# A change to a kernel

A Trainium2 kernel in raw Bass. Each change is traced through the code before it is run; then its result is given, and at the end why.

## The inputs

From the reference program:

~~~python
kernel_name = 'mk_adaln_d1_jaxref_r8_5c7f53'
~~~

The reference program's inputs, by name, type and shape:

~~~text
L0_attn_x: float32 [2, 1024, 128]
L0_attn_q_w: float32 [128, 128]
L0_attn_q_b: float32 [128]
L0_attn_k_w: float32 [128, 128]
L0_attn_k_b: float32 [128]
L0_attn_v_w: float32 [128, 128]
L0_attn_v_b: float32 [128]
L0_attn_o_w: float32 [128, 128]
L0_attn_o_b: float32 [128]
L0_ffn_gate_w: float32 [128, 8]
L0_ffn_w1: float32 [8, 128, 256]
L0_ffn_b1: float32 [8, 256]
L0_ffn_w2: float32 [8, 256, 128]
L0_ffn_b2: float32 [8, 128]
L0_ffn_ln_g: float32 [8, 128]
L0_ffn_ln_b: float32 [8, 128]
L0_c: float32 [2, 128]
L0_wmod: float32 [128, 768]
~~~

## The kernel

This version passes the check below. Parts that the changes do not touch are left out, as marked.

~~~python
import numpy as np
import concourse.bass as bass
from concourse import mybir
from contextlib import ExitStack
BATCH, SEQ, D = 2, 1024, 128
HEADS, DH, WINDOW = 16, 8, 32
EXPERTS, FF = 8, 256
P = 128
STEP = 256
TILES = STEP // P
STEPS = BATCH * SEQ // STEP
PER_BATCH = SEQ // STEP
BLK = WINDOW
KEYS = 2 * BLK
NBLK = STEP // BLK
GROUPS, HG = 4, 4
GC = HG * DH
QUARTERS = GROUPS
PAIRS = NBLK // 2
UNITS = NBLK
ROW = BLK + SEQ
CH = FF // P
HALF = EXPERTS // 2
VP = DH + 1
LN1_EPS, LN2_EPS, FFN_EPS = 1e-5, 1e-5, 1e-6
def build(nc, t, out):
# ... lines 27 to 32 left out
    with ctx:
        def sb(name, shape, dt=fp32):
            return ctx.enter_context(nc.sbuf_tensor(name, shape, dt))
        def sem(name):
            return ctx.enter_context(nc.semaphore(name))
        X = sb("x_tokens", [P, STEPS * TILES, D])
# ... lines 39 to 43 left out
        packs, part = {}, {}
        for name, (parts, rows) in PACKS.items():
# ... lines 46 to 56 left out
        cT, w_mod, ident, b_qk, w_qk = part["cT"], part["w_mod"], part["ident"], part["b_qk"], part["w_qk"]
        w_v, headmask, b_v, w_o = part["w_v"], part["headmask"], part["b_v"], part["w_o"]
        rep, maskf = part["rep"], part["masks"]
        center, iota, w_gate, b1 = part["center"], part["iota"], part["w_gate"], part["b1"]
        b_o = sb("b_o", [P, D])
# ... lines 62 to 71 left out
        ln_g = sb("ln_g", [P, EXPERTS, D])
        ln_b = sb("ln_b", [EXPERTS, D])
        center_r = sb("center_r", [P, D], f32r)
        rep16 = sb("rep16", [P, P], bf16)
        mask16 = sb("mask16", [P, 2, KEYS], bf16)
        ones = sb("ones", [2, P])
        one = sb("one", [P, 1])
        idle = sb("idle", [P, 512], bf16)
# ... lines 80 to 82 left out
        silu = sb("silu", [P, BATCH])
        silu_den = sb("silu_den", [P, BATCH])
        modT = sb("modT", [P, 4, BATCH])
        gates = sb("gates", [P, BATCH, 2, D])
        gate_sign = sb("gate_sign", [P, BATCH, 2, D])
        w_oG = sb("w_oG", [P, BATCH, D])
        b_oG = sb("b_oG", [P, BATCH, D])
        ln_gG = sb("ln_gG", [P, BATCH, EXPERTS, D])
        ln_bG = sb("ln_bG", [EXPERTS, BATCH, D])
# ... lines 92 to 99 left out
        xn2 = sb("xn2", [P, TILES, D])
        hT = sb("hT", [P, BATCH, ROW])
        kT = sb("kT", [P, BATCH, ROW])
        q_st = sb("q_st", [P, NBLK, HG, BLK])
        v_bd = sb("v_bd", [P, 2, PAIRS, HEADS, 2, VP])
        smax = sb("smax", [P, 2, UNITS])
        sdif = sb("sdif", [P, QUARTERS, UNITS * KEYS])
        prob = sb("prob", [P, QUARTERS, UNITS * KEYS])
        probT = sb("probT", [P, 2, PAIRS * P])
        rden = sb("rden", [P, NBLK * GROUPS])
        attn = sb("attn", [P, NBLK * GROUPS, DH])
        attnT = sb("attnT", [P, STEP])
        h2T = sb("h2T", [P, STEP])
        h2_hi = sb("h2_hi", [P, 2, STEP], f32r)
        h2_lo = sb("h2_lo", [P, 2, STEP], f32r)
        gsc = sb("gsc", [P, TILES, EXPERTS])
# ... lines 116 to 122 left out
        wsel = sb("wsel", [P, TILES, 2, EXPERTS])
        wexp = sb("wexp", [P, TILES, EXPERTS])
        wexpT = sb("wexpT", [EXPERTS, STEP])
        hid = sb("hid", [P, EXPERTS, CH, STEP])
        zsq = sb("zsq", [P, 2, HALF * D])
        zss = sb("zss", [P, 2, HALF])
        zvar = sb("zvar", [P, 2, HALF])
        zrstd = sb("zrstd", [P, 2, HALF])
        zcoef = sb("zcoef", [P, 2, HALF])
        ypart = sb("ypart", [P, TILES, EXPERTS, D])
# ... lines 133 to 143 stand in the diff
        b2_moved = sem("b2_moved")
        set_pool, set_act, set_pe = sem("set_pool"), sem("set_act"), sem("set_pe")
        set_vec, set_b2, set_att, silu_s = sem("set_vec"), sem("set_b2"), sem("set_att"), sem("silu_s")
        w1_hi_s, w1_lo_s, w2_s, lng_s, gates_s = sem("w1_hi_s"), sem("w1_lo_s"), sem("w2_s"), sem("lng_s"), sem("gates_s")
        v_front, v_att, v_ffn = sem("v_front"), sem("v_att"), sem("v_ffn")
        p_front, p_att, p_ffn = sem("p_front"), sem("p_att"), sem("p_ffn")
        stats1, rstd1_s, xn1_s, xT_s = sem("stats1"), sem("rstd1_s"), sem("xn1_s"), sem("xT_s")
        hT_s, k_proj, k_ready = sem("hT_s"), sem("k_proj"), sem("k_ready")
        q_proj, q_ready, v_proj, v_ready = sem("q_proj"), sem("q_ready"), sem("v_proj"), sem("v_ready")
        scored, shifted, exped = sem("scored"), sem("shifted"), sem("exped")
# ... lines 154 to 160 stand in the diff
        ss_s, coef_s, u_done, y_s = sem("ss_s"), sem("coef_s"), sem("u_done"), sem("y_s")
        stored, b_o_s, xb_s = sem("stored"), sem("b_o_s"), sem("xb_s")
        bias_o, bias_o_s = sem("bias_o"), sem("bias_o_s")
        ss_act = sem("ss_act")
        y_last = sem("y_last")
        w2_mean_s = sem("w2_mean_s")
        mask_s, set_idle = sem("mask_s"), sem("set_idle")
        block = ctx.enter_context(nc.Block())
# ... lines 169 to 175 stand in the diff
            return ap.rearrange("p (u k) -> p u k", k=KEYS)
        def steps(front, body):
            front(0)
            for i in range(STEPS + 1):
                body(i, i < STEPS, i > 0, i + 1 < STEPS)
        class Chain:
            def __init__(self, eng, s):
                self.eng, self.s, self.n = eng, s, 0
            def link(self, ins):
                self.n += 1
                ins.then_inc(self.s, 1)
                self.eng.wait_ge(self.s, self.n)
# ... lines 188 to 194 left out
        def _(sp):
# ... lines 196 to 203 left out
            sp.dma_start(b_o[:, :], t["b_o"].partition_broadcast(P)).then_inc(loaded_bo, 16)
            load_pack("ffn", loaded_ffn)
            for dst, name in F_LOADS:
                sp.dma_start(whole(dst), t[name]).then_inc(loaded_f, 16)
            sp.dma_start(ln_g[:, :, :], t["ln_g"].rearrange("e d -> (e d)").partition_broadcast(P)
                         .rearrange("p (e d) -> p e d", e=EXPERTS)).then_inc(loaded_f, 16)
# ... lines 210 to 213 left out
            for f in range(STEPS):
                sp.wait_ge(y_s, f + 1)
                if f == STEPS - 1:
                    sp.wait_ge(y_last, 1)
                sp.dma_start(out_view[:, TILES * f:TILES * (f + 1), :], yout[:, :, :]).then_inc(stored, 16)
            sp.wait_ge(stored, 16 * STEPS)
        @block.gpsimd
        def _(pool):
            g = nc.gpsimd
            cn, ca, cf = Chain(pool, p_front), Chain(pool, p_att), Chain(pool, p_ffn)
# ... lines 224 to 230 left out
            for half in range(2):
                rows = slice(half * KEYS, (half + 1) * KEYS)
                g.memset(v_bd[rows, :, :, :, half, DH:VP].rearrange("p a b h v -> p (a b h) v"), 1.0).then_inc(set_pool, 1)
# ... lines 234 to 238 left out
            def add_b_o(n):
# ... lines 240 to 242 left out
                xs = X[:, TILES * n:TILES * (n + 1), :]
                g.tensor_tensor(xs, xs, bc(b_oG[:, n // PER_BATCH, :], 1, TILES), ALU.add).then_inc(xb_s, 1)
            def coefficients(f, q):
# ... lines 246 to 256 left out
                if 4 * f + q - 1 > 0:
                    pool.wait_ge(u_done, 4 * f + q - 1)
                g.tensor_tensor(zcoef[:, b, :], zrstd[:, b, :], wexp[:, tt, half * HALF:(half + 1) * HALF],
                                ALU.mult).then_inc(coef_s, 1)
            def add_experts(f, q):
                half, tt = q // 2, q % 2
                at = half * HALF
                pool.wait_ge(u_done, 4 * f + q + 1)
# ... lines 265 to 267 left out
                if half == 1:
                    cf.link(g.tensor_tensor(ypart[:, tt, 0, :], ypart[:, tt, 0, :], ypart[:, tt, at, :], ALU.add))
                    pool.wait_ge(lnb_out, f + 1)
# ... lines 271 to 291 left out
            def gated_ln(b):
# ... lines 293 to 295 left out
                g.tensor_tensor(ln_bG[:, b, :], ln_b[:, :], gates[0:EXPERTS, b, 1, :], ALU.mult).then_inc(lng_s, 1)
            def front(n):
                rstd_front(n)
            def body(i, att, ffn, nxt):
# ... lines 300 to 306 left out
                if ffn:
# ... lines 308 to 312 left out
                if nxt:
                    add_b_o(n)
                if ffn and att:
# ... lines 316 to 321 left out
                if ffn:
# ... lines 323 to 325 left out
                if ffn:
                    coefficients(f, 3)
                if ffn and att:
                    add_experts(f, 2)
                    add_experts(f, 3)
                if i == STEPS:
# ... lines 332 to 335 left out
        def _(act):
# ... lines 337 to 339 left out
            a.activation(silu_den[:, :], cT[:, :], ACT.Exp, scale=-1.0).then_inc(set_act, 1)
            def take_hT(n):
                act.wait_ge(xT_s, n + 1)
                b, at = here(n)
                a.activation(hT[:, b, at + BLK:at + BLK + STEP], U[0][:, 0:STEP], ACT.Identity, bias=modT[:, 0, b:b + 1],
                             scale=modT[:, 1, b:b + 1]).then_inc(hT_s, 1)
            def take_k(n):
                act.wait_ge(k_proj, n + 1)
                b, at = here(n)
                a.activation(kT[:, b, at + BLK:at + BLK + STEP], U[1][:, 0:STEP], ACT.Identity,
                             bias=b_qk[:, 1:2]).then_inc(k_ready, 1)
            def take_v(n):
# ... lines 352 to 356 left out
                for half in range(2):
                    rows = slice(half * KEYS, (half + 1) * KEYS)
                    last = a.activation(v_bd[rows, n % 2, :, :, half, 0:DH].rearrange("p b h d -> p (b h) d"),
                                        U[1][rows, :].rearrange("p (m d) -> p m d", d=DH), ACT.Copy)
                last.then_inc(v_ready, 1)
            def exp(i, s):
                act.wait_ge(shifted, 4 * i + s + 1)
                if 4 * i + s - 3 > 0:
                    act.wait_ge(p_turned, 4 * i + s - 3)
                a.activation(prob[:, s, :], sdif[:, s, :], ACT.Exp, scale=float(DH) ** -0.5).then_inc(exped, 1)
            def take_probT(i, s):
# ... lines 368 to 374 stand in the diff
                    act.wait_ge(ss_s, 2 * f)
                a.activation(zsq[:, q % 2, :], z_bank(f, q)[:, :], ACT.Square).then_inc(sq_s, 1)
            def exp_weight(f):
                act.wait_ge(gdif_s, f + 1)
                a.activation(gexp[:, :], gdif[:, :], ACT.Exp).then_inc(gexp_s, 1)
            def square_sum(f, q):
# ... lines 381 to 383 left out
                for e in range(HALF):
# ... lines 385 to 389 left out
            def gelu(i, e):
# ... lines 391 to 394 left out
                for c in range(CH):
                    last = a.activation(hid[:, e, c, :], U[(e + 1) % 2][:, c * STEP:(c + 1) * STEP], ACT.Gelu,
                                        bias=b1[:, e, c:c + 1])
                last.then_inc(gelu_s, 1)
            def front(n):
                act.wait_ge(set_att, 1)
                take_hT(n)
# ... lines 402 to 404 left out
                a.activation(ones_r[:, :], ones[:, :], ACT.Copy)
                a.activation(center_r[:, :], center[:, :], ACT.Copy)
                act.wait_ge(loaded_f, ALL_F)
                a.activation(w1_hi[:, :, :, :], w1[:, :, :, :], ACT.Copy).then_inc(w1_hi_s, 1)
            def body(i, att, ffn, nxt):
                n, f = i + 1, i - 1
                if ffn:
                    exp_weight(f)
                if i == STEPS:
                    square_sum(f, 0)
                    square_sum(f, 1)
                    square_sum(f, 2)
                    square_sum(f, 3)
# ... lines 418 to 440 stand in the diff
                    square_sum(f, 2)
                if att:
                    gelu_table()
                if ffn and att:
# ... lines 445 to 456 left out
        def _(dve):
            v = nc.vector
            pre = Chain(dve, set_vec)
            cn, ca, cf = Chain(dve, v_front), Chain(dve, v_att), Chain(dve, v_ffn)
            def split(hi, lo, src):
                pre.link(v.tensor_copy(hi, src))
                return v.tensor_tensor(lo, src, hi.bitcast(fp32), ALU.subtract)
            def norm_stats(chain, at, mv):
                for tt in range(TILES):
                    last = v.bn_stats(stats[:, tt, :], X[:, at + tt, :])
                chain.link(last)
# ... lines 468 to 470 left out
            def normed(dst, at, mv, rstd):
                for tt in range(TILES):
                    last = v.tensor_scalar(dst[:, tt, :], X[:, at + tt, :],
                                           mv[:, tt, 0:1], rstd[:, tt:tt + 1], ALU.subtract, ALU.mult)
# ... lines 475 to 479 left out
                dve.wait_ge(rstd1_s, n + 1)
                if n > 0:
                    dve.wait_ge(xT_s, n)
                normed(xn1, TILES * n, mv1, rstd1).then_inc(xn1_s, 1)
# ... lines 484 to 497 stand in the diff
                v.tensor_tensor(by_key(sdif[:, s, :]), sc, bc(smax[:, s % 2, :], 2, KEYS),
# ... lines 499 to 505 stand in the diff
                dve.wait_ge(gexp_s, f + 1)
                cf.link(v.tensor_scalar(gden[:, :], gexp[:, :], 1.0, None, ALU.add))
                cf.link(v.reciprocal(gw[:, :, 0], gden[:, :]))
                cf.link(v.tensor_tensor(gw[:, :, 1], gexp[:, :], gw[:, :, 0], ALU.mult))
                for tt in range(TILES):
                    for j in range(2):
                        last = v.tensor_scalar(wsel[:, tt, j, :], iota[:, :], gidf[:, tt, j:j + 1],
                                               gw[:, tt, j:j + 1], ALU.is_equal, ALU.mult)
                cf.link(last)
                if f > 0:
                    dve.wait_ge(coef_s, 4 * f)
                if f > 0:
                    dve.wait_ge(wT_done, f)
                v.tensor_tensor(wexp[:, :, :], wsel[:, :, 0, :], wsel[:, :, 1, :], ALU.add).then_inc(wexp_s, 1)
            def weights_T(f):
# ... lines 521 to 538 stand in the diff
                    if f > 0:
# ... lines 540 to 550 stand in the diff
                dve.wait_ge(u_done, 4 * f + q + 1)
                for n in (2, 1):
                    cf.link(v.tensor_tensor(ypart[:, tt, at:at + n, :], ypart[:, tt, at:at + n, :],
                                            ypart[:, tt, at + n:at + 2 * n, :], ALU.add))
                if half == 1:
                    cf.link(v.tensor_tensor(ypart[:, tt, 0, :], ypart[:, tt, 0, :], ypart[:, tt, at, :], ALU.add))
# ... lines 557 to 566 stand in the diff
                ca.link(last)
                for tt in range(TILES):
                    last = v.max_index(gidx[:, tt, :], gtop[:, tt, :], gsc[:, tt, :])
                ca.link(last)
# ... lines 571 to 574 left out
            def turn_attn(i):
                if i > 0:
                    dve.wait_ge(o_done, i)
                v.transpose(attnT[:, :], attn[:, :, :].rearrange("p n d -> p (n d)")).then_inc(attn_ready, 1)
            def add_attn(i):
# ... lines 580 to 586 stand in the diff
                dve.wait_ge(rstd2_s, i + 1)
                if i > 0:
                    dve.wait_ge(x2T_s, i)
                normed(xn2, TILES * i, mv2, rstd2).then_inc(xn2_s, 1)
# ... lines 591 to 598 stand in the diff
            v.memset(idle[:, :], 0.0).then_inc(set_idle, 1)
            dve.wait_ge(loaded_mod, 16)
            dve.wait_ge(set_act, 1)
            pre.link(v.tensor_scalar(silu_den[:, :], silu_den[:, :], 1.0, None, ALU.add))
            pre.link(v.reciprocal(silu_den[:, :], silu_den[:, :]))
            v.tensor_tensor(silu[:, :], cT[:, :], silu_den[:, :], ALU.mult).then_inc(silu_s, 1)
# ... lines 605 to 611 stand in the diff
            def set_masks():
                dve.wait_ge(loaded_mask, 16)
                v.tensor_copy(rep16[:, :], rep[:, :])
                v.tensor_copy(mask16[:, :, :], maskf[:, :, :]).then_inc(mask_s, 1)
            gate_ps = zB[0][:, :].rearrange("p (b k d) -> p b k d", b=BATCH, k=2)
            flat = "p b k d -> p (b k d)"
            def set_gates_abs():
                v.tensor_scalar(gate_sign[:, :, :, :], gate_ps, 0.0, 2.0, ALU.is_ge, ALU.mult)
                pre.link(v.tensor_scalar(gates[:, :, :, :], gate_ps, -1.0, 0.25, ALU.mult, ALU.max))
            def set_gates():
                pre.link(v.tensor_tensor(gates[:, :, :, :], gate_ps, gates[:, :, :, :], ALU.max))
                v.scalar_tensor_tensor(gates[:, :, :, :].rearrange(flat), gate_sign[:, :, :, :].rearrange(flat),
                                       -1.0, gates[:, :, :, :].rearrange(flat), ALU.add, ALU.mult).then_inc(gates_s, 1)
            def gated_out():
                dve.wait_ge(gates_s, 1)
                v.tensor_tensor(w_oG[:, :, :], bc(w_o[:, :], 1, BATCH), gates[:, :, 0, :], ALU.mult)
                v.tensor_tensor(b_oG[:, :, :], bc(b_o[:, :], 1, BATCH), gates[:, :, 0, :], ALU.mult).then_inc(b_o_s, 1)
# ... lines 629 to 635 stand in the diff
                pre.link(v.tensor_scalar(b2_mean[:, :], b2_mean[:, :], 1.0 / D, None, ALU.mult))
                pre.link(v.tensor_scalar(b2[:, :], b2[:, :], b2_mean[:, :], None, ALU.subtract))
                split(b2_high[:, :], b2_low[:, :], b2[:, :]).then_inc(set_b2, 1)
            def set_w2_mean():
                pre.link(v.reduce_sum(w2_mean[:, :], w2[:, :, :], axis=AX))
                v.tensor_scalar(w2_mean[:, :], w2_mean[:, :], 1.0 / D, None, ALU.mult).then_inc(w2_mean_s, 1)
            def front(n):
                set_masks()
                set_gates_abs()
                dve.wait_ge(loaded_att, 16)
                mask_q(n)
                sum_b_o()
# ... lines 648 to 661 stand in the diff
                    normed_front(n)
                if i == 0:
                    set_gates()
                if ffn and att:
                    add_ln_b(f)
                    scale(f, 0)
# ... lines 668 to 672 left out
                if ffn and att:
                    scale(f, 1)
                if nxt:
                    mask_q(n)
                if att:
                    take_pv(i)
                    turn_attn(i)
                    add_attn(i)
# ... lines 681 to 687 stand in the diff
                    scale(f, 3)
# ... lines 689 to 696 stand in the diff
                    scale(f, 0)
                    scale(f, 1)
                    add_ln_b(f)
                    scale(f, 2)
                    add_experts(f, 1)
                    scale(f, 3)
# ... lines 703 to 705 left out
        def _(pe):
            mm, tr = nc.tensor.matmul, nc.tensor.transpose
            def three(outp, a_hi, a_lo, b_hi, b_lo):
                mm(outp, a_hi, b_hi, start=True, stop=False)
                mm(outp, a_hi, b_lo, start=False, stop=False)
                return mm(outp, a_lo, b_hi, start=False, stop=True)
            def keep_warm(count):
                for _ in range(count):
                    mm(zB[1][:, :], idle[:, 0:P], idle[:, :], start=True, stop=True)
# ... lines 715 to 727 stand in the diff
                    at = (2 * b + n) * D
                    last = mm(zB[0][:, at:at + D], silu[:, b:b + 1].to_broadcast([P, P]), w_mod[:, j, :],
                              start=True, stop=True)
            last.then_inc(set_pe, 1)
            def turn_x(n):
                if n == 0:
                    pe.wait_ge(loaded_proj, 16)
                pe.wait_ge(xn1_s, n + 1)
                if 8 * n - 8 > 0:
                    pe.wait_ge(gelu_s, 8 * n - 8)
                for tt in range(TILES):
                    last = tr(U[0][:, tt * P:(tt + 1) * P], xn1[:, tt, :], ident[:, :])
# ... lines 740 to 745 stand in the diff
            def proj_q(n):
                pe.wait_ge(hT_s, n + 1)
                b, at = here(n)
                mm(U[0][:, 0:STEP], w_qk[:, 0, :], hT[:, b, at + BLK:at + BLK + STEP], start=True,
# ... lines 750 to 755 stand in the diff
                        key = at + (2 * m + half) * BLK
# ... lines 757 to 823 stand in the diff
                                  probT[:, s % 2, m * P + h * BLK:m * P + (h + 1) * BLK],
# ... lines 825 to 831 stand in the diff
                    down_start(f, q)
                for e in range(part * HALF // 2, (part + 1) * HALF // 2):
                    ee = half * HALF + e
                    for c in range(CH):
                        last = mm(z_bank(f, q)[:, e * D:(e + 1) * D], hid[:, ee, c, tt * P:(tt + 1) * P],
                                  w2[:, ee * CH + c, :], start=False, stop=e == HALF - 1 and c == CH - 1,
                                  skip_group_check=True)
                if part == 1:
                    last.then_inc(z_done, 1)
            def down_start(f, q):
                if f == 0 and q == 0:
                    pe.wait_ge(w2_s, 1)
                    pe.wait_ge(b2_moved, 32)
# ... lines 845 to 851 stand in the diff
                bank, tok = z_bank(f, q), slice(tt * P, (tt + 1) * P)
                by_e = bank[:, :].rearrange("p (e d) -> p e d", d=D)
                mm(by_e, h2_hi[:, f % 2, tok], bc(center_r[:, :], 1, HALF), start=True, stop=False, skip_group_check=True)
                mm(by_e, h2_lo[:, f % 2, tok], bc(center_r[:, :], 1, HALF), start=False, stop=False, skip_group_check=True)
                mm(by_e, ones_r[:, :], b2_rows[:, half * HALF:(half + 1) * HALF, :], start=False, stop=False,
# ... lines 857 to 888 stand in the diff
                turn_x(n)
                keep_warm(6)
                proj_k(n)
                proj_q(n)
                pe.wait_ge(loaded_att, 16)
                keep_warm(2)
                proj_v(n)
# ... lines 896 to 992 stand in the diff
                    down(i, 2, 0)
                    down(i, 2, 1)
            steps(front, body)
def kernel(**inputs):
# ... lines 997 to 1000 left out
    order = np.arange(D).reshape(GROUPS, HG, DH).transpose(1, 0, 2).reshape(D)
    w_qk = np.stack([a("attn_q_w").T, a("attn_k_w").T], 1)
    b_qk = np.stack([a("attn_q_b"), a("attn_k_b")], 1)
    j, k = np.arange(BLK)[:, None], np.arange(KEYS)[None, :]
    inner = np.where((k > j) & (k <= j + BLK), 0.0, -1e30)
    first = np.where((k > j) & (k <= j + BLK) & (k >= BLK), 0.0, -1e30)
    masks = np.tile(np.stack([first, inner], 1), (GROUPS, 1, 1))
    f4 = np.float32
    arrays = {
        "x": a("attn_x"), "w_qk": w_qk, "b_qk": b_qk, "w_v": a("attn_v_w").T,
        "b_v": a("attn_v_b")[order][:, None], "w_o": a("attn_o_w").T[order], "b_o": a("attn_o_b"),
        "w_mod": a("wmod").reshape(D, 6, D), "cT": a("c").T,
        "ident": np.eye(P, dtype=f4), "rep": np.tile(np.eye(BLK, dtype=f4), (GROUPS, HG)), "masks": masks.astype(f4),
        "headmask": (np.arange(P)[:, None] % GC // DH == np.arange(HG)[None, :]).astype(f4),
        "iota": np.broadcast_to(np.arange(EXPERTS, dtype=f4), (P, EXPERTS)),
        "center": (np.eye(D) - 1.0 / D).astype(f4),
        "w_gate": a("ffn_gate_w"), "w1": a("ffn_w1").reshape(EXPERTS, D, CH, P).transpose(1, 0, 2, 3),
        "b1": a("ffn_b1").reshape(EXPERTS, CH, P).transpose(2, 0, 1),
        "w2": a("ffn_w2").reshape(EXPERTS * CH, P, D).transpose(1, 0, 2), "b2": a("ffn_b2"),
        "ln_g": a("ffn_ln_g"), "ln_b": a("ffn_ln_b"),
    }
    def pack(rows, *names):
        cols = [arrays.pop(name) for name in names]
        return np.concatenate([np.concatenate([c.reshape(c.shape[0], -1), np.zeros((rows - c.shape[0], c[0].size), f4)])
                               for c in cols], 1)
    arrays.update(
        pack_mod=pack(P, "cT", "w_mod"), pack_proj=pack(P, "ident", "b_qk", "w_qk"),
        pack_att=pack(P, "w_v", "headmask", "b_v", "w_o"), pack_mask=pack(P, "rep", "masks"),
        pack_ffn=pack(P, "center", "iota", "w_gate", "b1"))
# ... lines 1030 to 1033 left out
    out = nc.dram_tensor("out_x", (BATCH, SEQ, D), mybir.dt.float32, kind="ExternalOutput").ap()
# ... lines 1035 to 1037 left out
~~~

## The check

Each version is built for the chip and then run in the instruction-level simulator with its race detector on. The run must end, and the outputs must be finite and agree with the reference within bounds. A version can fail by a data race, a semaphore race, a deadlock, NaN or inf, wrong values, a read of memory that it has not written, or a refusal by the build. The simulator fills memory that was never written with NaN and refuses most reads of bytes that still belong to an earlier tile.

## Change 1, to the kernel above

~~~diff
--- before.py
+++ after.py
@@ -133,11 +133,9 @@
         yout = sb("yout", [P, TILES, D])
         def bank(name, shape=(P, 512), dt=fp32):
             return ctx.enter_context(nc.psum_tensor(name, list(shape), dt))
-        scoreB = [bank("score0"), bank("score1")]
-        probTB = bank("probT_bank")
+        S = [bank("score0"), bank("score1"), bank("score2"), bank("score3")]
         U = [bank("turns0"), bank("turns1")]
         zB = [bank("z0"), bank("z1")]
-        M = bank("misc")
         loaded_x, loaded_mod, loaded_proj = sem("loaded_x"), sem("loaded_mod"), sem("loaded_proj")
         loaded_att, loaded_mask, loaded_bo = sem("loaded_att"), sem("loaded_mask"), sem("loaded_bo")
         loaded_ffn, loaded_f, loaded_rest = sem("loaded_ffn"), sem("loaded_f"), sem("loaded_rest")
@@ -154,7 +152,7 @@
         p_turned, p_out, pv_done = sem("p_turned"), sem("p_out"), sem("pv_done")
         attn_ready, o_done, x1_s = sem("attn_ready"), sem("o_done"), sem("x1_s")
         stats2, rstd2_s, xn2_s, x2T_s = sem("stats2"), sem("rstd2_s"), sem("xn2_s"), sem("x2T_s")
-        h2_s = sem("h2_s")
+        h2_s, h2T_s = sem("h2_s"), sem("h2T_s")
         gate_done, g_out, gdif_s, gexp_s, wexp_s = sem("gate_done"), sem("g_out"), sem("gdif_s"), sem("gexp_s"), sem("wexp_s")
         wT_done, wT_out, lnb_done, lnb_out = sem("wT_done"), sem("wT_out"), sem("lnb_done"), sem("lnb_out")
         up_done, gelu_s, z_done, sq_s = sem("up_done"), sem("gelu_s"), sem("z_done"), sem("sq_s")
@@ -169,7 +167,7 @@
         def bc(ap, dim, n):
             return ap.unsqueeze(dim).to_broadcast([*ap.shape[:dim], n, *ap.shape[dim:]])
         def z_bank(f, q):
-            return scoreB[q % 2] if f == STEPS - 1 and q > 1 else zB[q % 2]
+            return S[q] if f == STEPS - 1 and q > 1 else zB[q % 2]
         def here(n):
             return n // PER_BATCH, n % PER_BATCH * STEP
         def by_key(ap):
@@ -368,7 +366,7 @@
                 act.wait_ge(p_turned, 4 * i + s + 1)
                 if 4 * i + s - 1 > 0:
                     act.wait_ge(pv_done, 4 * i + s - 1)
-                a.activation(probT[:, s % 2, :], probTB[:, :], ACT.Copy).then_inc(p_out, 1)
+                a.activation(probT[:, s % 2, :], S[s][:, :], ACT.Copy).then_inc(p_out, 1)
             def square(f, q):
                 act.wait_ge(z_done, 4 * f + q + 1)
                 if f > 0:
@@ -418,23 +416,22 @@
                 if att:
                     exp(i, 0)
                     exp(i, 1)
+                    take_probT(i, 0)
                     exp(i, 2)
                 if ffn and att:
                     square(f, 0)
                 if att:
-                    take_probT(i, 0)
+                    take_probT(i, 1)
                     exp(i, 3)
+                    take_probT(i, 2)
+                if nxt:
+                    take_hT(n)
                 if ffn and att:
                     square(f, 1)
-                if nxt:
-                    take_hT(n)
-                if att:
-                    take_probT(i, 1)
-                    take_probT(i, 2)
+                if att:
+                    take_probT(i, 3)
                 if nxt:
                     take_k(n)
-                if att:
-                    take_probT(i, 3)
                 if nxt:
                     take_v(n)
                 if ffn and att:
@@ -484,14 +481,14 @@
             def mask_q(n):
                 dve.wait_ge(q_proj, n + 1)
                 if n > 0:
-                    dve.wait_ge(scored, 2 * n)
+                    dve.wait_ge(scored, n)
                 for h in range(HG):
                     last = v.tensor_scalar(q_st[:, :, h, :], U[0][:, 0:STEP].rearrange("p (b q) -> p b q", q=BLK),
                                            b_qk[:, 0:1], headmask[:, h:h + 1], ALU.add, ALU.mult)
                 last.then_inc(q_ready, 1)
             def shift(i, s):
-                dve.wait_ge(scored, 2 * i + s // 2 + 1)
-                sc = by_key(scoreB[s % 2][:, :])
+                dve.wait_ge(scored, i + 1)
+                sc = by_key(S[s][:, :])
                 ca.link(v.reduce_max(smax[:, s % 2, :], sc, axis=AX))
                 if 4 * i + s - 3 > 0:
                     dve.wait_ge(exped, 4 * i + s - 3)
@@ -499,7 +496,7 @@
                                 ALU.subtract).then_inc(shifted, 1)
             def take_pv(i):
                 dve.wait_ge(pv_done, 4 * i + 4)
-                pv = M[:, 0:NBLK * GROUPS * VP].rearrange("p (u v) -> p u v", v=VP)
+                pv = S[0][:, 0:NBLK * GROUPS * VP].rearrange("p (u v) -> p u v", v=VP)
                 ca.link(v.reciprocal(rden[:, :], pv[:, :, DH]))
                 ca.link(v.tensor_tensor(attn[:, :, :], pv[:, :, 0:DH], bc(rden[:, :], 2, DH), ALU.mult))
             def weights(f):
@@ -521,18 +518,18 @@
                 dve.wait_ge(wT_done, f + 1)
                 if f > 0:
                     dve.wait_ge(lnb_done, f)
-                v.tensor_copy(wexpT[:, :], M[0:EXPERTS, 0:STEP]).then_inc(wT_out, 1)
+                v.tensor_copy(wexpT[:, :], U[1][0:EXPERTS, 0:STEP]).then_inc(wT_out, 1)
             def add_ln_b(f):
                 dve.wait_ge(lnb_done, f + 1)
                 xs = X[:, TILES * f:TILES * (f + 1), :]
-                v.tensor_tensor(xs, xs, M[:, 0:STEP].rearrange("p (a d) -> p a d", d=D), ALU.add).then_inc(lnb_out, 1)
+                v.tensor_tensor(xs, xs, U[1][:, STEP:2 * STEP].rearrange("p (a d) -> p a d", d=D), ALU.add).then_inc(lnb_out, 1)
             def zsum(f, q):
                 dve.wait_ge(sq_s, 2 * f + q + 1)
                 if 4 * f + q - 1 > 0:
                     dve.wait_ge(coef_s, 4 * f + q - 1)
                 v.reduce_sum(zss[:, q % 2, :], zsq[:, q % 2, :].rearrange("p (e d) -> p e d", d=D),
                              axis=AX).then_inc(ss_s, 1)
-            def scale(f, q):
+            def scale(f, q, part=None):
                 half, tt, b = q // 2, q % 2, f // PER_BATCH
                 dve.wait_ge(coef_s, 4 * f + q + 1)
                 if q == 0:
@@ -540,11 +537,12 @@
                         dve.wait_ge(y_s, f)
                     if f == 0 or f == PER_BATCH:
                         dve.wait_ge(lng_s, b + 1)
-                for e in range(HALF):
+                for e in range(HALF) if part is None else range(2 * part, 2 * part + 2):
                     ee = half * HALF + e
                     last = v.scalar_tensor_tensor(ypart[:, tt, ee, :], z_bank(f, q)[:, e * D:(e + 1) * D],
                                                   zcoef[:, q % 2, e:e + 1], ln_gG[:, b, ee, :], ALU.mult, ALU.mult)
-                last.then_inc(u_done, 1)
+                if part != 0:
+                    last.then_inc(u_done, 1)
             def add_experts(f, q):
                 half, tt = q // 2, q % 2
                 at = half * HALF
@@ -557,10 +555,11 @@
                     dve.wait_ge(stored, 16 * f)
                     v.tensor_tensor(yout[:, tt, :], ypart[:, tt, 0, :], X[:, TILES * f + tt, :],
                                     ALU.add).then_inc(y_s, 1)
+            def take_gate(i):
+                dve.wait_ge(gate_done, i + 1)
+                v.tensor_copy(gsc[:, :, :], U[0][:, 0:TILES * EXPERTS].rearrange("p (a e) -> p a e", e=EXPERTS)
+                              ).then_inc(g_out, 1)
             def top_two(i):
-                dve.wait_ge(gate_done, i + 1)
-                v.tensor_copy(gsc[:, :, :], M[:, 0:TILES * EXPERTS].rearrange("p (a e) -> p a e", e=EXPERTS)
-                              ).then_inc(g_out, 1)
                 dve.wait_ge(g_out, i + 1)
                 for tt in range(TILES):
                     last = v.max(gtop[:, tt, :], gsc[:, tt, :])
@@ -580,7 +579,7 @@
                 dve.wait_ge(o_done, i + 1)
                 dve.wait_ge(xb_s, i + 1)
                 xs = X[:, TILES * i:TILES * (i + 1), :]
-                v.tensor_tensor(xs, xs, M[:, 0:STEP].rearrange("p (a d) -> p a d", d=D), ALU.add).then_inc(x1_s, 1)
+                v.tensor_tensor(xs, xs, S[1][:, 0:STEP].rearrange("p (a d) -> p a d", d=D), ALU.add).then_inc(x1_s, 1)
                 dve.wait_ge(x1_s, i + 1)
                 norm_stats(ca, TILES * i, mv2).then_inc(stats2, 1)
             def normed_second(i):
@@ -591,8 +590,9 @@
             def take_h2T(i):
                 b = i // PER_BATCH
                 dve.wait_ge(x2T_s, i + 1)
-                ca.link(v.tensor_scalar(h2T[:, :], M[:, 0:STEP], modT[:, 3, b:b + 1],
-                                        modT[:, 2, b:b + 1], ALU.mult, ALU.add))
+                v.tensor_scalar(h2T[:, :], U[1][:, 0:STEP], modT[:, 3, b:b + 1],
+                                modT[:, 2, b:b + 1], ALU.mult, ALU.add).then_inc(h2T_s, 1)
+                dve.wait_ge(h2T_s, i + 1)
                 ca.link(v.tensor_copy(h2_hi[:, i % 2, :], h2T[:, :]))
                 v.tensor_tensor(h2_lo[:, i % 2, :], h2T[:, :], h2_hi[:, i % 2, :].bitcast(fp32),
                                 ALU.subtract).then_inc(h2_s, 1)
@@ -605,7 +605,7 @@
             stats_front(0)
             normed_front(0)
             dve.wait_ge(set_pe, 2)
-            mod_ps = M[:, 0:4 * BATCH].rearrange("p (j b) -> p j b", b=BATCH)
+            mod_ps = S[0][:, 0:4 * BATCH].rearrange("p (j b) -> p j b", b=BATCH)
             v.tensor_scalar(modT[:, 0:4:2, :], mod_ps[:, 0:4:2, :], 0.0, None, ALU.add)
             v.tensor_scalar(modT[:, 1:4:2, :], mod_ps[:, 1:4:2, :], 1.0, None, ALU.add).then_inc(set_att, 1)
             dve.wait_ge(set_att, 1)
@@ -629,7 +629,7 @@
             def sum_b_o():
                 dve.wait_ge(loaded_bo, 16)
                 dve.wait_ge(bias_o, 1)
-                v.tensor_tensor(b_o[:, :], b_o[:, :], probTB[:, 0:D], ALU.add).then_inc(bias_o_s, 1)
+                v.tensor_tensor(b_o[:, :], b_o[:, :], S[3][:, 0:D], ALU.add).then_inc(bias_o_s, 1)
             def set_ffn_bias():
                 dve.wait_ge(loaded_f, ALL_F)
                 pre.link(v.reduce_sum(b2_mean[:, :], b2[:, :], axis=AX))
@@ -648,14 +648,12 @@
                 stats_front(n + 1)
                 shift(n, 0)
                 shift(n, 1)
+                shift(n, 2)
+                shift(n, 3)
             def body(i, att, ffn, nxt):
                 n, f = i + 1, i - 1
                 if ffn and att:
                     weights(f)
-                if att:
-                    shift(i, 2)
-                    shift(i, 3)
-                if ffn and att:
                     zsum(f, 0)
                     weights_T(f)
                 if nxt:
@@ -681,7 +679,11 @@
                     normed_second(i)
                     take_h2T(i)
                 if ffn and att:
-                    scale(f, 2)
+                    scale(f, 2, 0)
+                if att:
+                    take_gate(i)
+                if ffn and att:
+                    scale(f, 2, 1)
                 if att:
                     top_two(i)
                 if ffn and att:
@@ -689,8 +691,8 @@
                 if i + 2 < STEPS:
                     stats_front(n + 1)
                 if nxt:
-                    shift(n, 0)
-                    shift(n, 1)
+                    for s in range(GROUPS):
+                        shift(n, s)
                 if i == STEPS:
                     weights(f)
                     weights_T(f)
@@ -715,13 +717,13 @@
             def keep_warm_last(count):
                 pe.wait_ge(gelu_s, 8 * (STEPS - 1))
                 for _ in range(count):
-                    mm(U[1][:, :], idle[:, 0:P], idle[:, :], start=True, stop=True)
+                    mm(U[0][:, :], idle[:, 0:P], idle[:, :], start=True, stop=True)
             pe.wait_ge(set_idle, 1)
             keep_warm(7)
             pe.wait_ge(loaded_mod, 16)
             pe.wait_ge(silu_s, 1)
             for n, j in enumerate((0, 1, 3, 4)):
-                last = mm(M[:, n * BATCH:(n + 1) * BATCH], w_mod[:, j, :], silu[:, :], start=True, stop=True)
+                last = mm(S[0][:, n * BATCH:(n + 1) * BATCH], w_mod[:, j, :], silu[:, :], start=True, stop=True)
             last.then_inc(set_pe, 1)
             for b in range(BATCH):
                 for n, j in enumerate((2, 5)):
@@ -740,6 +742,8 @@
                 last.then_inc(xT_s, 1)
             def proj_k(n):
                 pe.wait_ge(hT_s, n + 1)
+                if n > 1:
+                    pe.wait_ge(wT_out, n - 1)
                 b, at = here(n)
                 mm(U[1][:, 0:STEP], w_qk[:, 1, :], hT[:, b, at + BLK:at + BLK + STEP], start=True,
                    stop=True).then_inc(k_proj, 1)
@@ -750,6 +754,8 @@
                    stop=True).then_inc(q_proj, 1)
             def proj_v(n):
                 pe.wait_ge(k_ready, n + 1)
+                if n > 1:
+                    pe.wait_ge(lnb_out, n - 1)
                 b, at = here(n)
                 for m in range(PAIRS):
                     for half in range(2):
@@ -757,67 +763,53 @@
                         last = mm(U[1][half * KEYS:(half + 1) * KEYS, m * D:(m + 1) * D], hT[:, b, key:key + KEYS],
                                   w_v[:, :], start=True, stop=True)
                 last.then_inc(v_proj, 1)
-            def up(i, e, nxt):
+            def up(i, e):
                 if e == 0:
                     if i == 0:
                         pe.wait_ge(w1_lo_s, 2)
                     pe.wait_ge(h2_s, i + 1)
-                if e < 2 and nxt:
-                    if e == 0:
-                        pe.wait_ge(v_ready, i + 2)
-                    else:
-                        pe.wait_ge(q_ready, i + 2)
-                elif e < 2:
-                    if i > 0:
-                        pe.wait_ge(gelu_s, 8 * i)
-                else:
-                    if 8 * i + e - 1 > 0:
-                        pe.wait_ge(gelu_s, 8 * i + e - 1)
+                if e == 1:
+                    pe.wait_ge(g_out, i + 1)
+                if e > 1:
+                    pe.wait_ge(gelu_s, 8 * i + e - 1)
                 for c in range(CH):
                     last = three(U[(e + 1) % 2][:, c * STEP:(c + 1) * STEP], w1_hi[:, e, c, :], w1_lo[:, e, c, :],
                                  h2_hi[:, i % 2, :], h2_lo[:, i % 2, :])
                 last.then_inc(up_done, 1)
-            def scores(i, j):
-                if j == 0:
-                    pe.wait_ge(k_ready, i + 1)
-                    pe.wait_ge(q_ready, i + 1)
-                    if i > 0:
-                        pe.wait_ge(shifted, 4 * i)
+            def scores(i):
+                pe.wait_ge(k_ready, i + 1)
+                pe.wait_ge(q_ready, i + 1)
+                if i == 0:
+                    pe.wait_ge(bias_o_s, 1)
                 else:
-                    pe.wait_ge(shifted, 4 * i + 2)
+                    pe.wait_ge(x1_s, i)
+                    pe.wait_ge(p_out, 4 * i)
                 b, at = here(i)
-                groups = (2 * j, 2 * j + 1)
                 rows = [slice(g * GC, (g + 1) * GC) for g in range(GROUPS)]
                 lead = 1 if at == 0 else 0
-                for g in groups:
+                for g in range(GROUPS):
                     if lead:
-                        mm(scoreB[g % 2][:, 0:KEYS], rep16[rows[g], :], mask16[rows[g], 0, :], start=True, stop=False,
+                        mm(S[g][:, 0:KEYS], rep16[rows[g], :], mask16[rows[g], 0, :], start=True, stop=False,
                            skip_group_check=True)
-                    mm(by_key(scoreB[g % 2][:, lead * KEYS:]), rep16[rows[g], :],
+                    mm(by_key(S[g][:, lead * KEYS:]), rep16[rows[g], :],
                        bc(mask16[rows[g], 1, :], 1, NBLK - lead), start=not lead, stop=False, skip_group_check=True)
                 for blk in range(NBLK):
-                    for g in groups:
+                    for g in range(GROUPS):
                         key = at + blk * BLK
-                        last = mm(scoreB[g % 2][:, blk * KEYS:(blk + 1) * KEYS],
+                        last = mm(S[g][:, blk * KEYS:(blk + 1) * KEYS],
                                   q_st[rows[g], blk, :, :].rearrange("p h q -> p (h q)"), kT[rows[g], b, key:key + KEYS],
                                   start=False, stop=blk == NBLK - 1, skip_group_check=True)
                 last.then_inc(scored, 1)
             def turn(i, s):
                 pe.wait_ge(exped, 4 * i + s + 1)
-                if i == 0 and s == 0:
-                    pe.wait_ge(bias_o_s, 1)
-                if 4 * i + s > 0:
-                    pe.wait_ge(p_out, 4 * i + s)
                 for m in range(PAIRS):
-                    last = tr(probTB[:, m * P:(m + 1) * P], prob[:, s, m * P:(m + 1) * P], ident[:, :])
+                    last = tr(S[s][:, m * P:(m + 1) * P], prob[:, s, m * P:(m + 1) * P], ident[:, :])
                 last.then_inc(p_turned, 1)
             def values(i, s):
                 pe.wait_ge(p_out, 4 * i + s + 1)
                 if s == 0:
                     pe.wait_ge(v_ready, i + 1)
-                    if i > 0:
-                        pe.wait_ge(lnb_out, i)
-                pv = M[:, 0:NBLK * GROUPS * VP].rearrange("p (b g v) -> p b g v", g=GROUPS, v=VP)
+                pv = S[0][:, 0:NBLK * GROUPS * VP].rearrange("p (b g v) -> p b g v", g=GROUPS, v=VP)
                 for m in range(PAIRS):
                     for h in range(HG):
                         last = mm(pv[h * BLK:(h + 1) * BLK, 2 * m:2 * m + 2, s, :],
@@ -825,7 +817,7 @@
                                   v_bd[:, i % 2, m, HG * s + h, :, :], start=True, stop=True)
                 last.then_inc(pv_done, 1)
             def bias_of_v():
-                mm(probTB[:, 0:D], b_v[:, :].to_broadcast([P, P]), w_o[:, :], start=True, stop=True).then_inc(bias_o, 1)
+                mm(S[3][:, 0:D], b_v[:, :].to_broadcast([P, P]), w_o[:, :], start=True, stop=True).then_inc(bias_o, 1)
             def down(f, q, part):
                 half, tt = q // 2, q % 2
                 if part == 0:
@@ -845,7 +837,7 @@
                 half, tt = q // 2, q % 2
                 pe.wait_ge(gelu_s, 8 * f + HALF * (half + 1))
                 if f == STEPS - 1 and q > 1:
-                    pe.wait_ge(shifted, 4 * STEPS)
+                    pe.wait_ge(p_out, 4 * STEPS)
                 else:
                     if 4 * f + q - 1 > 0:
                         pe.wait_ge(u_done, 4 * f + q - 1)
@@ -857,32 +849,41 @@
                    skip_group_check=True)
             def turn_weights(f):
                 pe.wait_ge(wexp_s, f + 1)
-                for tt in range(TILES):
-                    last = tr(M[0:EXPERTS, tt * P:(tt + 1) * P], wexp[:, tt, :], ident[:, :])
+                pe.wait_ge(gelu_s, 8 * f + 7)
+                for tt in range(TILES):
+                    last = tr(U[1][0:EXPERTS, tt * P:(tt + 1) * P], wexp[:, tt, :], ident[:, :])
                 last.then_inc(wT_done, 1)
             def ln_b_sum(f):
                 if f == 0 or f == PER_BATCH:
                     pe.wait_ge(lng_s, f // PER_BATCH + 1)
                 pe.wait_ge(wT_out, f + 1)
                 for tt in range(TILES):
-                    last = mm(M[:, tt * D:(tt + 1) * D], wexpT[:, tt * P:(tt + 1) * P], ln_bG[:, f // PER_BATCH, :],
+                    last = mm(U[1][:, STEP + tt * D:STEP + (tt + 1) * D], wexpT[:, tt * P:(tt + 1) * P], ln_bG[:, f // PER_BATCH, :],
                               start=True, stop=True)
                 last.then_inc(lnb_done, 1)
             def out_proj(i):
                 pe.wait_ge(attn_ready, i + 1)
                 for tt in range(TILES):
-                    last = mm(M[:, tt * D:(tt + 1) * D], attnT[:, tt * P:(tt + 1) * P], w_oG[:, i // PER_BATCH, :],
+                    last = mm(S[1][:, tt * D:(tt + 1) * D], attnT[:, tt * P:(tt + 1) * P], w_oG[:, i // PER_BATCH, :],
                               start=True, stop=True)
                 last.then_inc(o_done, 1)
             def turn_x2(i):
                 pe.wait_ge(xn2_s, i + 1)
-                for tt in range(TILES):
-                    last = tr(M[:, tt * P:(tt + 1) * P], xn2[:, tt, :], ident[:, :])
+                if i + 1 < STEPS:
+                    pe.wait_ge(v_ready, i + 2)
+                else:
+                    pe.wait_ge(lnb_out, i)
+                for tt in range(TILES):
+                    last = tr(U[1][:, tt * P:(tt + 1) * P], xn2[:, tt, :], ident[:, :])
                 last.then_inc(x2T_s, 1)
             def gate(i):
-                pe.wait_ge(h2_s, i + 1)
-                for tt in range(TILES):
-                    last = mm(M[:, tt * EXPERTS:(tt + 1) * EXPERTS], h2T[:, tt * P:(tt + 1) * P], w_gate[:, :],
+                pe.wait_ge(h2T_s, i + 1)
+                if i + 1 < STEPS:
+                    pe.wait_ge(q_ready, i + 2)
+                else:
+                    pe.wait_ge(gelu_s, 8 * i)
+                for tt in range(TILES):
+                    last = mm(U[0][:, tt * EXPERTS:(tt + 1) * EXPERTS], h2T[:, tt * P:(tt + 1) * P], w_gate[:, :],
                               start=True, stop=True)
                 last.then_inc(gate_done, 1)
             def front(n):
@@ -896,97 +897,91 @@
                 bias_of_v()
                 keep_warm(6)
                 pe.wait_ge(mask_s, 1)
-                scores(n, 0)
+                scores(n)
             def body(i, att, ffn, nxt):
                 n, f = i + 1, i - 1
+                if ffn and att:
+                    down(f, 0, 0)
                 if i == 0:
-                    keep_warm(6)
-                if ffn and att:
-                    down(f, 0, 0)
-                if att:
-                    scores(i, 1)
+                    keep_warm(5)
+                if att:
+                    turn(i, 0)
                 if ffn and att:
                     down(f, 0, 1)
                 if i == 0:
-                    keep_warm(5)
-                if att:
-                    turn(i, 0)
+                    keep_warm(2)
+                if att:
+                    turn(i, 1)
                 if ffn:
                     turn_weights(f)
                 if i == STEPS:
                     down(f, 3, 0)
                     down(f, 3, 1)
+                if i == 0:
+                    keep_warm(2)
+                if att:
+                    values(i, 0)
+                if i == STEPS - 1:
+                    keep_warm_last(2)
                 if ffn and att:
                     down(f, 1, 0)
+                if i == 0:
+                    keep_warm(1)
+                if att:
+                    turn(i, 2)
+                if nxt:
+                    turn_x(n)
+                if att:
+                    values(i, 1)
+                if ffn and att:
                     down(f, 1, 1)
                 if ffn:
                     ln_b_sum(f)
-                if i == 0:
-                    keep_warm(3)
-                if nxt:
-                    turn_x(n)
-                if i == 0:
-                    keep_warm(2)
-                if att:
-                    turn(i, 1)
-                    values(i, 0)
-                if i == STEPS - 1:
-                    keep_warm_last(2)
-                if att:
-                    turn(i, 2)
-                if ffn and att:
-                    down(f, 2, 0)
-                if att:
-                    values(i, 1)
-                if i == STEPS - 1:
-                    keep_warm_last(2)
+                if att:
+                    turn(i, 3)
+                    values(i, 2)
                 if nxt:
                     proj_k(n)
                     proj_q(n)
-                if att:
-                    turn(i, 3)
-                    values(i, 2)
+                if ffn and att:
+                    down(f, 2, 0)
+                if att:
+                    values(i, 3)
+                if nxt:
+                    proj_v(n)
+                if ffn and att:
+                    down(f, 2, 1)
                 if i == STEPS - 1:
                     keep_warm_last(3)
-                if nxt:
-                    proj_v(n)
-                if att:
-                    values(i, 3)
-                if ffn and att:
-                    down(f, 2, 1)
-                if i == STEPS - 1:
-                    keep_warm_last(5)
+                if att:
+                    out_proj(i)
                 if ffn and att:
                     down(f, 3, 0)
-                if att:
-                    out_proj(i)
+                    down(f, 3, 1)
+                if att:
+                    turn_x2(i)
+                if nxt:
+                    scores(n)
                 if i == STEPS - 1:
                     keep_warm_last(4)
-                if ffn and att:
-                    down(f, 3, 1)
-                if att:
-                    turn_x2(i)
-                if i == 0:
-                    keep_warm(1)
-                if att:
-                    up(i, 0, nxt)
-                    up(i, 1, nxt)
+                if att:
                     gate(i)
-                    up(i, 2, nxt)
-                    up(i, 3, nxt)
-                    up(i, 4, nxt)
-                if att:
-                    up(i, 5, nxt)
-                if nxt:
-                    scores(n, 0)
+                if att:
+                    up(i, 0)
+                    up(i, 1)
+                    up(i, 2)
+                    up(i, 3)
+                    up(i, 4)
+                if att:
+                    up(i, 5)
                 if i == STEPS - 1:
                     down(i, 0, 0)
                 if att:
-                    up(i, 6, nxt)
+                    up(i, 6)
                 if i == STEPS - 1:
                     down(i, 0, 1)
                 if att:
-                    up(i, 7, nxt)
+                    up(i, 7)
                 if i == STEPS - 1:
                     down(i, 1, 0)
                     down(i, 1, 1)
~~~

### Trace

1. The hunks in order.
 - Banks: `scoreB[2]`, `probTB` and `M` go; `S[0..3]` comes. With `U[2]` and `zB[2]` that is 8 banks of [128,512] fp32 before and after.
 - `h2T_s` is added. `z_bank` gives `S[q]` for the last step's q 2 and 3.
 - ACT: `take_probT` reads `S[s]`; body order changes.
 - DVE: `mask_q`, `shift` count `scored` once per step; `take_pv` reads `S[0]`; `weights_T` reads `U[1][0:8,0:256]`; `add_ln_b` reads `U[1][:,256:512]`; `scale` gets `part`; `take_gate` is split off on `U[0]`; `add_attn` reads `S[1]`; `take_h2T` reads `U[1]`; setup moves to `S[0]`, `S[3]`; all four shifts run at the end of a body.
 - PE: `keep_warm_last` writes `U[0]`; `proj_k` waits `wT_out`, `proj_v` waits `lnb_out`; `up`, `scores`, `turn`, `values`, `down_start`, `turn_weights`, `ln_b_sum`, `out_proj`, `turn_x2`, `gate` change banks and waits; body is reordered.

2. Does the S family hold through a step? `scores(i)` writes all four banks after `x1_s >= i` and `p_out >= 4*i`. For i=1 that is `add_attn(0)` (last reader of `S[1]`) and all four probT copies. `S[0]`'s last reader `take_pv(0)` is linked before `attn_ready`, so before `o_done` and `x1_s`. For i=0 `bias_o_s` covers `S[3]`, and `set_att` precedes `hT_s`, covering `mod_ps` in `S[0]`. Closed.

3. Does `turn(i,s)` overwrite scores still being read? It waits `exped >= 4i+s+1`; that exp waited on `shifted`, whose instruction is the last reader of `S[s]`. The removed `p_out` wait guarded a shared bank that no longer exists. `values(i,0)` writes `S[0]` after `p_out >= 4i+1`, the copy that empties it. `out_proj` writes `S[1]` after `attn_ready`, which follows `pv_done 4i+4`, hence `p_out 4i+4`. All closed by those waits.

4. Counts. `mask_q(n)` waits `scored >= n`: `scores(n-1)` raises it to n. `shift(i,s)` waits i+1. With `part=0`, `scale` makes no increment and `part=1` makes one, so `u_done` still rises by one per q. `scale(f,2,0)` and `(f,2,1)` cover e 0,1 then 2,3. These agree.

5. U[0] uses. `turn_x(n)` waits `gelu_s >= 8n-8`. `gate(i)` waits `q_ready >= i+2`, and in the last step `gelu_s >= 56`. `take_gate` raises `g_out`; `up(i,1)`, which writes `U[0]`, waits `g_out >= i+1`. `up(i,e)` for e>1 waits `gelu_s >= 8i+e-1`, the gelu of e-2. `keep_warm_last` at i=7 waits 56; `q_ready 8` was already met inside `scores(7)`. Nothing reads `U[0]` then. Closed.

6. Deadlock? For a middle trip i=3, f=2, n=4, PE goes turn 0, turn 1, values 0, turn 2, `turn_x(4)`, values 1, `ln_b_sum(2)`, turn 3, values 2, `proj_k(4)`, `proj_q(4)`, `down(2,2,0)`, values 3, `proj_v(4)`. ACT goes exp 0, exp 1, copy 0, exp 2, square 0, copy 1, exp 3, copy 2, `take_hT(4)`, square 1, copy 3, `take_k`, `take_v`. Copy 2 needs `pv_done 13` and turn 2, both earlier on PE. Turn 3 needs exp 3, ahead of copy 2. `down(2,2,0)` needs `u_done 9`, from `scale(2,0)`, which precedes `mask_q(4)` on DVE. `down(2,3,0)` needs `u_done 10`, `scale(2,1)`, also before `mask_q`. `scores(4)` sits before `gate(3)`, but needs only `x1_s`, `p_out`, `q_ready`, `k_ready`, all of them earlier. `gate(3)` waits on `h2T_s`, which needs only `turn_x2(3)`. No cycle is seen.

7. U[1], writers and readers in order. `turn_weights(f)` waits `gelu_s >= 8f+7`: gelu e=6 is the last to read `U[1]`, since e=7 uses `U[0]`. `weights_T` copies it and raises `wT_out`; `ln_b_sum(f)` waits `wT_out >= f+1` before writing columns 256:512. `turn_x2(i)` waits `v_ready >= i+2`, or `lnb_out >= 7` at i=7, so `add_ln_b(6)` is done. `up(i,0)` waits `h2_s`, behind `take_h2T`'s read. These close.

8. Is `proj_k(n)` ordered with `add_ln_b(f)`? `proj_k` writes `mm(U[1][:, 0:STEP], ...)` after `hT_s >= n+1` and `if n > 1: pe.wait_ge(wT_out, n - 1)`. With n=4 that is `wT_out >= 3`, the copy of f=2: it protects columns 0:256 only. `add_ln_b(2)` reads `U[1][:, STEP:2 * STEP]` on DVE after `lnb_done >= 3` and raises `lnb_out` to 3. The wait on `lnb_out` stands in `proj_v`: `pe.wait_ge(lnb_out, n - 1)`, later in PE's queue.
 The bytes are disjoint: columns 0:256 against 256:512. The bank is the same 2 KiB bank, on all 128 partitions. The Trainium skill (PSUM) states that TensorE writing and VectorE reading one bank and quadrant at once collide even at disjoint columns, and that guarding goes by bank and quadrant, not address.

9. Does anything indirect order that pair? Between `ln_b_sum(2)` and `proj_k(4)` PE meets `exped 16` (turn 3) and `p_out 15` (values 2). `exped 16` depends on shifts from the previous DVE body. `p_out 15` depends on ACT, which depends on PE turns and values. `hT_s 5` follows `take_hT(4)`, behind `xT_s 5` and so `xn1_s`; on DVE `normed_front(n)` comes before `add_ln_b(f)`, so it carries no order from it. ACT's `square(f,1)` may wait on `ss_s 2f`, an earlier step's sums. So no path runs from `add_ln_b(2)` to `proj_k(4)`. DVE can lag there, since `weights`, `zsum(f,0)`, `weights_T` and `normed_front` stand ahead of it. ACT's `take_k`, reading `U[1][:, 0:256]`, is likewise unordered with that DVE read, and the Trainium skill counts reads against reads too. The pair first appears at i=1 (f=0, n=2) and recurs through i=6.

10. Did the old layout have such a pair? `values(i,0)` then waited `lnb_out >= i` before touching `M`, so `add_ln_b` was ordered against every later writer of its bank. The new wait in `proj_v` protects overlapping bytes but leaves `proj_k` open.

11. The remaining places. `down_start(7, q>1)` waits `p_out 32` before using `S[2]`, `S[3]`: closed. `h2T` is rewritten in `take_h2T(i+1)` after `x2T_s`, behind `gate(i)` on PE with `g_out`: closed. No operand changes engine legality: no GpSimd PSUM access is added and every output stays inside a bank.

12. Forecast: no deadlock, no wrong count and no byte overlap is found. The fault is PE's `proj_k` write to `U[1]`, and ACT's `take_k` read behind it, beside DVE's `add_ln_b` read of the same bank, with no semaphore between. If accesses are judged by bank, as the Trainium skill requires, this is reported first, as a PSUM bank conflict. A detector going only by bytes would let it pass, which leaves some doubt.

Verdict before the run: it fails with a data race (chance of passing: 34 in 100).

### Result

The version failed with a data race.

~~~text
PsumBankConflict: PSUM bank conflict (core 0): PE WRITE(turns1) and the earlier DVE READ(turns1) both use PSUM bank 5, partitions 0-31, and nothing orders them: the earlier instruction is DVE instruction #95 and engine PE is only synchronized with DVE instructions through #94.
Prior Instruction I-1464 : DVE TensorTensor wait:S[lnb_done]>=1 out=[dt.float32@x_tokens_set:[[2048, 128], [1, 256]]] in=[dt.float32@x_tokens_set:[[2048, 128], [1, 256]], dt.float32@turns1_set+256:[[512, 128], [1, 256]]] op=AluOpType.add  update:S[lnb_out]++1
Current Instruction I-2737 :  PE Matmult wait:S[wT_out]>=1 out=[dt.float32@turns1_set:[[512, 128], [1, 256]]] in=[dt.float32@hT_set+544:[[2112, 128], [1, 256]], dt.float32@pack_proj_set+258:[[386, 128], [1, 128]]] start_tensor_calc=True stop_tensor_calc=True tile_size=(128, 128) tile_position=(0, 0)  update:S[k_proj]++1
~~~

## Trying a fix

Steps 8 and 9 found it. I-2737 is `proj_k(2)`, waiting `wT_out>=1`; I-1464, DVE instruction #95, is `add_ln_b(0)`, which raises `lnb_out`. PE is synchronized only through #94. `proj_k` must wait on `lnb_out`, because the wait in `proj_v` comes after this write.

~~~diff
--- before.py
+++ after.py
@@ -744,5 +744,5 @@
                 pe.wait_ge(hT_s, n + 1)
                 if n > 1:
-                    pe.wait_ge(wT_out, n - 1)
+                    pe.wait_ge(lnb_out, n - 1)
                 b, at = here(n)
                 mm(U[1][:, 0:STEP], w_qk[:, 1, :], hT[:, b, at + BLK:at + BLK + STEP], start=True,
~~~

`lnb_out >= n - 1` puts every `proj_k` write, and `take_k` behind it, after `add_ln_b(n - 2)`. The new risk is a deadlock, but `ln_b_sum(f)` is ahead of `proj_k(n)` on PE, and `add_ln_b(f)` is ahead of `mask_q(n)` on DVE, so no cycle is seen. `ln_b_sum` already waits for the dropped `wT_out` count. Another bank pair hidden by the first stop, or left-out lines, leave some doubt. Chance of passing: 86 in 100.

The patched version passed the check.

The run confirms that `lnb_out` in `proj_k` removes the reported conflict, and no second fault shows; the patched version was not run on a chip. The patch cures the fault. It gives up the overlap of `proj_k(n)` with `add_ln_b(n - 2)`. The same wait in `proj_v` is now redundant, and no other place to mend is seen.

## Why change 1 failed

The rule comes from the message and the PSUM page: two engines must not touch one PSUM bank and quadrant with nothing to order them, even at disjoint columns. Before the change `add_ln_b` read `M` while `proj_k` wrote `U[1]`, and `values(i, 0)` waited `lnb_out` before it reused `M`.

A chip is exposed too. By the same page, a TensorE write and a VectorE read that touch one bank and quadrant at the same time raise `PSUM_COLLISION`, and the reader mostly gets wrong data.

The trace in hindsight. The forecast was right. Step 8 decided it, and step 9's finding that no other path orders the pair holds.

One reason in step 9 is false: "DVE can lag there, since `weights`, `zsum(f,0)`, `weights_T` and `normed_front` stand ahead of it". `ln_b_sum(2)` waits `wT_out >= 3` and `turn_x(4)` waits `xn1_s >= 5`, both ahead of `proj_k(4)` on PE, so those four are over. What remains open is `add_ln_b(2)` itself, between `lnb_done` and `lnb_out`.

The result settles step 12's doubt: this detector judges by bank. Step 9's `take_k` pair is not named in the message. The patched version orders it as well, because `take_k` waits `k_proj`.

To carry over. When buffers are repacked into one PSUM bank, check that any two accesses to one bank and quadrant from different engines, reads and writes alike, are ordered by some chain of waits, even where their columns are disjoint.
